# A change to a kernel

A Trainium2 kernel in Tile for eight cores. Each change is traced through the code before it is run; then its result is given, and at the end why.

## The inputs

From the reference program:

~~~python
kernel_name = 'mk_conv_seq_d1_conv_nhwc256_f00ea6'
~~~

The reference program's inputs, by name, type and shape, before any split over the cores:

~~~text
x: bfloat16 [16, 64, 64, 256]
L0_conv_qkv_w: bfloat16 [256, 768]
L0_conv_qkv_b: bfloat16 [768]
L0_conv_proj_w: bfloat16 [256, 256]
L0_conv_proj_b: bfloat16 [256]
L0_conv_n1_w: bfloat16 [256]
L0_conv_n1_b: bfloat16 [256]
L0_conv_n2_w: bfloat16 [256]
L0_conv_n2_b: bfloat16 [256]
L0_conv_mlp_w1: bfloat16 [256, 512]
L0_conv_mlp_b1: bfloat16 [512]
L0_conv_mlp_w2: bfloat16 [512, 256]
L0_conv_mlp_b2: bfloat16 [256]
~~~

## The kernel

This version passes the check below.

~~~python
import math
import ml_dtypes
import numpy as np
import concourse.bass as bass
import concourse.tile as tile
from concourse import mybir
from concourse.libnrt import ArmIdentity
from concourse.kernels.custom_comms.operand import get_peer_info
BF = mybir.dt.bfloat16
F32 = mybir.dt.float32
U16 = mybir.dt.uint16
ACT = mybir.ActivationFunctionType
ALU = mybir.AluOpType
POOL = mybir.EngineType.Pool
SP = mybir.EngineType.SP
NARM = 512
Q0 = [0, 9, 18, 27, 36, 45, 54]
QN = [9, 9, 9, 9, 9, 9, 10]
K0 = [0, 8, 17, 26, 35, 44, 53]
STYPE = [0, 1, 1, 1, 1, 1, 2]
SCALE = 32 ** -0.5
BIG = -30000.0
LIFT = 24.0
def input_shard_spec():
    return {"x": (("core_a", "core_b", "hbm"), None, None, None)}
def _rel(s, i):
    return min(max(i - 1, 0), 61) - K0[s]
def _runs(s):
    step = 3 if QN[s] == 9 else 2
    return [list(range(b, b + step)) for b in range(0, 6, step)] + [[6]]
def _mask_tables():
    left = np.zeros((128, 128), np.float32)
    for r in range(9):
        for a in range(11):
            for b in range(11):
                if not (r <= a <= r + 2):
                    left[r, a * 11 + b] = BIG
                if not (r <= b <= r + 2):
                    left[9 + r, a * 11 + b] = BIG
    left[18] = LIFT / SCALE
    offs = {}
    cols = []
    o = 0
    for ty, s in ((0, 0), (1, 1), (2, 6)):
        for blocks in _runs(s):
            offs[(ty, blocks[0])] = o
            for i in range(Q0[s], Q0[s] + QN[s]):
                for blk, j in [(b, j) for b in blocks for j in range(Q0[b], Q0[b] + QN[b])]:
                    v = np.zeros(32, np.float32)
                    v[_rel(s, i)] = 1.0
                    v[9 + _rel(blk, j)] = 1.0
                    v[18] = 1.0
                    cols.append(v)
                    o += 1
    right = np.stack(cols, axis=1)
    l4 = np.zeros((128, 128), np.float32)
    r4 = np.zeros((128, o), np.float32)
    for g in range(4):
        l4[32 * g:32 * g + 32] = left[:32]
        r4[32 * g:32 * g + 32] = right
    return l4, r4, offs, o
def kernel(tc, ins, outs):
    nc = tc.nc
    I = {k.replace("L0_conv_", ""): v for k, v in ins.items()}
    x2d = I["x"].rearrange("b h w c -> (b h w) c")
    out2d = outs[0].rearrange("b h w c -> (b h w) c")
    l4, r4, moffs, mtot = _mask_tables()
    l4_d = nc.inline_tensor(l4.astype(ml_dtypes.bfloat16), name="mask_left")
    r4_d = nc.inline_tensor(r4.astype(ml_dtypes.bfloat16), name="mask_right")
    eye_d = nc.inline_tensor(np.eye(128, dtype=np.float32), name="eye128")
    log2pa = {}
    for k in range(NARM):
        a = ArmIdentity(k, n=NARM)
        log2pa[(a.node_id_4, a.logical)] = a.pa
    from contextlib import ExitStack
    es = ExitStack()
    with es:
        sb = lambda name, bufs: es.enter_context(tc.sbuf_pool(name=name, bufs=bufs))
        order = ExitStack()
        order.enter_context(tc.manual_schedule(engines={mybir.EngineType.Activation, mybir.EngineType.PE}))
        cp = sb("const", 1)
        xp = sb("xp", 16)
        hp = sb("hp", 1)
        h1p = sb("h1p", 3)
        h2p = sb("h2p", 4)
        qkp = sb("qkp", 2)
        vp = sb("vp", 2)
        dp = es.enter_context(tc.tile_pool(name="dp", bufs=1, space=bass.MemoryType.DRAM))
        pp = sb("pp", 2)
        rp = sb("rp", 2)
        tp = sb("tp", 2)
        up = sb("up", 3)
        gp = sb("gp", 3)
        op = sb("op", 2)
        mp = sb("mp", 1)
        sp = sb("sp", 2)
        psS = es.enter_context(tc.psum_pool(name="psS", bufs=1))
        psO = es.enter_context(tc.psum_pool(name="psO", bufs=1))
        psW = es.enter_context(tc.psum_pool(name="psW", bufs=3))
        xT = [[xp.tile([128, 2, 512], BF, name=f"xT{i}_{j}", tag="xT") for j in range(8)] for i in range(2)]
        def load(img):
            for j in range(8):
                nc.sync.dma_start_transpose(xT[img][j][:], x2d[img * 4096 + j * 512: img * 4096 + (j + 1) * 512, :])
        def const(shape, dt, name):
            return cp.tile(shape, dt, name=name)
        wqkv_raw = gp.tile([128, 2, 768], BF, name="wqkv_raw", tag="G")
        w1_raw = gp.tile([128, 2, 512], BF, name="w1_raw", tag="G")
        wp_raw = gp.tile([128, 2, 256], BF, name="wp_raw", tag="G")
        wqkv = const([128, 2, 768], BF, "wqkv")
        wp = const([128, 2, 256], BF, "wp")
        w1 = const([128, 2, 512], BF, "w1")
        w2 = const([128, 4, 256], BF, "w2")
        vecs = const([128, 18], BF, "vecs")
        vecf = const([128, 18], F32, "vecf")
        b1c = const([128, 4], BF, "b1c")
        stats = const([128, 32], F32, "stats")
        nstat = [0]
        def stat():
            nstat[0] += 1
            return {"accum_out": stats[:, nstat[0] - 1:nstat[0]]} if nstat[0] <= 32 else {}
        b2b = const([128, 2, 256], BF, "b2b")
        ident = const([128, 128], BF, "ident")
        ml = const([128, 128], BF, "ml")
        mr = const([128, mtot], BF, "mr")
        ones = const([128, 32], BF, "ones")
        qkb = const([128, 2], F32, "qkb")
        pbe = const([128, 2], F32, "pbe")
        b1e = const([128, 4], F32, "b1e")
        vbb = const([128, 2], BF, "vbb")
        SET = "natural_log_exp_and_others"
        def load(img, js):
            for j in js:
                nc.sync.dma_start_transpose(xT[img][j][:], x2d[img * 4096 + j * 512: img * 4096 + (j + 1) * 512, :])
        nc.scalar.preload_act_table_set(SET)
        with nc.allow_non_contiguous_dma("small vectors"):
            vec = lambda nm, c, n, q: q.dma_start(vecs[:, c:c + n], I[nm].rearrange("(m p) -> p m", p=128))
            load(0, range(2))
            vec("n1_w", 0, 2, nc.scalar)
            nc.sync.dma_start(wqkv_raw[:], I["qkv_w"].rearrange("(k p) m -> p k m", p=128))
            vec("n1_b", 2, 2, nc.scalar)
            vec("qkv_b", 8, 6, nc.scalar)
            load(0, range(2, 4))
            nc.sync.dma_start(ml[:], l4_d[:])
            nc.sync.dma_start(mr[:], r4_d[:])
            load(0, range(4, 8))
            vec("n2_w", 4, 2, nc.gpsimd)
            vec("n2_b", 6, 2, nc.gpsimd)
            vec("proj_b", 14, 2, nc.gpsimd)
            nc.gpsimd.dma_start(ident[:], eye_d[:])
            nc.sync.dma_start(wp_raw[:], I["proj_w"].rearrange("(k p) m -> p k m", p=128))
            nc.sync.dma_start(w1_raw[:], I["mlp_w1"].rearrange("(k p) m -> p k m", p=128))
            nc.sync.dma_start(w2[:], I["mlp_w2"].rearrange("(k p) m -> p k m", p=128))
            nc.sync.dma_start(b1c[:], I["mlp_b1"].rearrange("(m p) -> p m", p=128))
            for t in range(2):
                nc.sync.dma_start(b2b[:, t, :], I["mlp_b2"][:].partition_broadcast(128))
        load(1, range(8))
        nc.vector.memset(ones[:], 2.0 ** -68)
        def fold0():
            nc.vector.tensor_copy(vecf[:, 0:4], vecs[:, 0:4])
            nc.vector.tensor_copy(vecf[:, 8:14], vecs[:, 8:14])
            for k in range(2):
                nc.vector.tensor_scalar(wqkv[:, k, 0:512], wqkv_raw[:, k, 0:512], vecf[:, k:k + 1], None, op0=ALU.mult)
                nc.vector.tensor_scalar(wqkv[:, k, 512:768], wqkv_raw[:, k, 512:768], vecf[:, k:k + 1], 2.0 ** -64, op0=ALU.mult, op1=ALU.mult)
        def fold_bias(dst, w, m, src, add):
            pb = psW.tile([128, 512], F32, name="pw", tag="w")
            for k in range(2):
                nc.tensor.matmul(pb[:, 0:1], w[:, k, m * 128:(m + 1) * 128], src[k], start=(k == 0), stop=(k == 1))
            nc.vector.tensor_tensor(dst, pb[:, 0:1], add, op=ALU.add)
        def fold1():
            n1b = [vecs[:, 2 + k:3 + k] for k in range(2)]
            for m in range(2):
                fold_bias(qkb[:, m:m + 1], wqkv_raw, m, n1b, vecf[:, 8 + m:9 + m])
            for m in range(2):
                fold_bias(vbb[:, m:m + 1], wqkv_raw, 4 + m, n1b, vecf[:, 12 + m:13 + m])
        def fold2():
            nc.vector.tensor_scalar(wp[:], wp_raw[:], 2.0 ** -68, None, op0=ALU.mult)
            nc.vector.tensor_copy(vecf[:, 4:8], vecs[:, 4:8])
            nc.vector.tensor_copy(vecf[:, 14:16], vecs[:, 14:16])
            for k in range(2):
                nc.vector.tensor_scalar(w1[:, k, :], w1_raw[:, k, :], vecf[:, 4 + k:5 + k], None, op0=ALU.mult)
            for m in range(2):
                fold_bias(pbe[:, m:m + 1], wp_raw, m, [vbb[:, k:k + 1] for k in range(2)], vecf[:, 14 + m:15 + m])
            for m in range(4):
                fold_bias(b1e[:, m:m + 1], w1_raw, m, [vecs[:, 6 + k:7 + k] for k in range(2)], b1c[:, m:m + 1])
        class Asinh:
            def __init__(self, dst, src, before=None, sq=None, mul=None):
                self.dst, self.src, self.before = dst, src, before
                self.sq, self.mul = sq or nc.gpsimd, mul or nc.gpsimd
            def prep(self):
                if self.before:
                    self.before()
                self.u = up.tile([128, 2, 512], F32, name="u", tag="u")
                self.sq.tensor_tensor(self.u[:], self.src[:], self.src[:], op=ALU.mult)
            def ln(self):
                nc.scalar.activation(self.u[:], self.u[:], ACT.Ln, bias=1.0)
            def p1(self):
                self.ln()
                self.root()
            def root(self):
                u, x = self.u, self.src
                nc.scalar.activation(u[:], u[:], ACT.Exp, scale=0.5)
                sg = tp.tile([128, 2, 512], BF, name="sg", tag="sg")
                nc.vector.tensor_scalar(sg[:].bitcast(U16), x[:].bitcast(U16), 0x7FFF, None, op0=ALU.bitwise_and)
                nc.vector.tensor_tensor(u[:], sg[:], u[:], op=ALU.add)
            def p2(self):
                u, x = self.u, self.src
                sg = tp.tile([128, 2, 512], BF, name="sn", tag="sn", bufs=3)
                d = self.dst()
                L = tp.tile([128, 2, 512], BF, name="L", tag="L")
                nc.scalar.activation(L[:], u[:], ACT.Ln)
                nc.vector.tensor_scalar(sg[:].bitcast(U16), x[:].bitcast(U16), 0x8000, 0x3F80, op0=ALU.bitwise_and, op1=ALU.bitwise_or)
                v = lambda t: t[:].rearrange("p k (r c) -> p k r c", c=64)
                self.mul.tensor_tensor(d, v(L), v(sg), op=ALU.mult)
        big = lambda nm: hp.tile([128, 64, 2, 64], BF, name=nm)
        Qi, Ki = big("Qi"), big("Ki")
        H1 = {}
        Vd = [dp.tile([4096, 256], BF, name=f"Vd{i}") for i in range(2)]
        A = [big("A")] * 2
        H2 = {}
        G = {}
        def chunk_out(store, img, j, pool, nm):
            def make():
                store[img, j] = h = pool.tile([128, 2, 512], BF, name=nm, tag=nm)
                return h[:].rearrange("p k (r c) -> p k r c", c=64)
            return make
        def a1(img, j, sq=None, mul=None):
            return Asinh(chunk_out(H1, img, j, h1p, "h1"), xT[img][j], sq=sq, mul=mul)
        def proj(img, j):
            for m in range(2):
                ps = psW.tile([128, 512], F32, name="pw", tag="w")
                for hh in range(2):
                    nc.tensor.matmul(ps[:].rearrange("p (r c) -> p r c", c=64), wp[:, hh, m * 128:(m + 1) * 128],
                                     A[img][:, 8 * j:8 * j + 8, hh, :], start=(hh == 0), stop=(hh == 1))
                xt = xT[img][j]
                nc.vector.scalar_tensor_tensor(xt[:, m, :], ps[:], pbe[:, m:m + 1], xt[:, m, :], op0=ALU.add, op1=ALU.add, **stat())
        def a2(img, j, sq=None, mul=None):
            return Asinh(chunk_out(H2, img, j, h2p, "h2"), xT[img][j], before=lambda: proj(img, j), sq=sq, mul=mul)
        def qkv(img, j):
            h = H1[img, j]
            Vst = vp.tile([128, 4, 256], BF, name="Vst", tag="Vst")
            def vproj(i):
                ps = psW.tile([128, 512], F32, name="pw", tag="w")
                for t in range(2):
                    for k in range(2):
                        nc.tensor.matmul(ps[:, t * 256:(t + 1) * 256], h[:, k, (2 * i + t) * 128:(2 * i + t + 1) * 128],
                                         wqkv[:, k, 512:768], start=(k == 0), stop=(k == 1))
                if j < 2 and img == 0:
                    nc.scalar.activation(Vst[:, 2 * i:2 * i + 2, :], ps[:].rearrange("p (t c) -> p t c", t=2), ACT.Copy)
                else:
                    nc.vector.tensor_copy(Vst[:, 2 * i:2 * i + 2, :], ps[:].rearrange("p (t c) -> p t c", t=2))
                if i == 1:
                    nc.sync.dma_start(Vd[img][j * 512:(j + 1) * 512, :].rearrange("(t p) c -> p t c", p=128), Vst[:])
            def proj_to(dst, m, bias):
                ps = psW.tile([128, 512], F32, name="pw", tag="w")
                for k in range(2):
                    nc.tensor.matmul(ps[:], wqkv[:, k, m * 128:(m + 1) * 128], h[:, k, :], start=(k == 0), stop=(k == 1))
                d = dst[:, 8 * j:8 * j + 8, m % 2, :]
                p = ps[:].rearrange("p (r c) -> p r c", c=64)
                if bias:
                    nc.vector.tensor_scalar(d, p, qkb[:, m:m + 1], None, op0=ALU.add)
                else:
                    nc.vector.tensor_copy(d, p)
            return [lambda: vproj(0), lambda: vproj(1), lambda: proj_to(Ki, 2, False), lambda: proj_to(Ki, 3, False),
                    lambda: proj_to(Qi, 0, True), lambda: proj_to(Qi, 1, True)]
        def windows(img, s):
            Kt = qkp.tile([128, 2, 7, 121], BF, name="Kt", tag="K")
            Vt = vp.tile([128, 7, 256], BF, name="Vt", tag="V")
            vd = Vd[img][:].rearrange("(r c) d -> r c d", c=64)
            for b in range(7):
                nc.sync.dma_start(Vt[:121, b, :], vd[K0[s]:K0[s] + 11, K0[b]:K0[b] + 11, :])
            for b in range(7):
                nc.gpsimd.tensor_copy(Kt[:, :, b, :].rearrange("p k (r c) -> p k r c", c=11),
                                      Ki[:, K0[s]:K0[s] + 11, :, K0[b]:K0[b] + 11].rearrange("p r k c -> p k r c"))
            return head_groups(img, s, (Kt, Vt))
        class HG:
            def __init__(self, img, s, blocks, hhs, QKV):
                self.img, self.s, self.blocks, self.hhs = img, s, blocks, hhs
                self.Kt, self.Vt = QKV
                self.nr = QN[s]
                self.w = sum(QN[b] for b in blocks)
                self.n = self.nr * self.w
                self.shift = None
                self.m = self.n * len(hhs)
            def block(self, t, b):
                o = Q0[b] - Q0[self.blocks[0]]
                return t.rearrange("p (r c) -> p r c", c=self.w)[:, :, o:o + QN[b]]
            def at(self, t, hh, g):
                o = self.hhs.index(hh) * self.n
                return t[:121, g, o:o + self.n]
            def true_max(self):
                n, nr = self.n, self.nr
                self.shift = mp.tile([128, 256], BF, name="shift", tag="shift")
                ones_row = mp.tile([128, 128], BF, name="ones_row", tag="ones_row")
                nc.vector.memset(ones_row[:], 1.0)
                self.ones_row = ones_row
                for e, hh in enumerate(self.hhs):
                    for b in self.blocks:
                        w = QN[b]
                        nq = nr * w
                        Qp = mp.tile([128, 100], BF, name="Qp", tag="Qp")
                        nc.vector.tensor_copy(Qp[:, :nq].rearrange("p (r c) -> p r c", c=w),
                                              Qi[:, Q0[self.s]:Q0[self.s] + nr, hh, Q0[b]:Q0[b] + w])
                        mo = moffs[(STYPE[self.s], self.blocks[0])]
                        mrb = self.block(mr[:, mo:mo + n], b)
                        sh = self.block(self.shift[:, e * n:e * n + n], b)
                        Mp = mp.tile([128, 100], BF, name="Mp", tag="Mp")
                        nc.vector.tensor_copy(Mp[:, :nq].rearrange("p (r c) -> p r c", c=w), mrb)
                        for g in range(4):
                            rows = slice(32 * g, 32 * g + 32)
                            ps = psW.tile([128, 512], F32, name="pw", tag="w")
                            nc.tensor.matmul(ps[:nq, :121], Mp[32 * g:32 * g + 19, :nq], ml[32 * g:32 * g + 19, :121],
                                             start=True, stop=False, tile_position=(32 * g, 0))
                            nc.tensor.matmul(ps[:nq, :121], Qp[rows, :nq], self.Kt[rows, hh, b, :],
                                             start=False, stop=True, tile_position=(32 * g, 0))
                            top = mp.tile([128, 1], F32, name="top", tag="top")
                            nc.vector.tensor_reduce(top[:nq], ps[:nq, :121], axis=mybir.AxisListType.X, op=ALU.max)
                            nc.vector.tensor_scalar(top[:nq], top[:nq], -LIFT / SCALE, None, op0=ALU.add)
                            neg = mp.tile([128, 32], BF, name="neg", tag="neg")
                            nc.vector.tensor_scalar(neg[:nq, :], ones[:nq, :], top[:nq, 0:1], -(2.0 ** 68), op0=ALU.mult, op1=ALU.mult)
                            pt = psW.tile([128, 512], F32, name="pw", tag="w")
                            nc.tensor.matmul(pt[rows, :nq], neg[:nq, :], ident[:nq, :nq], start=True, stop=True, tile_position=(0, 32 * g))
                            nc.vector.tensor_copy(sh[rows], pt[rows, :nq].rearrange("p (r c) -> p r c", c=w))
            def scores(self):
                n, nr = self.n, self.nr
                mo = moffs[(STYPE[self.s], self.blocks[0])]
                self.S = S = psS.tile([128, 4, 512], F32, name="S", tag="S")
                for hh in self.hhs:
                    for g in range(4):
                        nc.tensor.matmul(self.at(S, hh, g), ml[32 * g:32 * g + 19, :121], mr[32 * g:32 * g + 19, mo:mo + n],
                                         start=True, stop=False, tile_position=(32 * g, 0))
                    if self.shift is not None:
                        o = self.hhs.index(hh) * n
                        for g in range(4):
                            nc.tensor.matmul(self.at(S, hh, g), self.ones_row[32 * g:32 * g + 1, :121],
                                             self.shift[32 * g:32 * g + 1, o:o + n], start=False, stop=False, tile_position=(32 * g, 0))
                    for b in self.blocks:
                        w = QN[b]
                        for g in range(4):
                            nc.tensor.matmul(self.block(self.at(S, hh, g), b),
                                             self.Kt[32 * g:32 * g + 32, hh, b, :],
                                             Qi[32 * g:32 * g + 32, Q0[self.s]:Q0[self.s] + nr, hh, Q0[b]:Q0[b] + w],
                                             start=False, stop=(b == self.blocks[-1]), tile_position=(32 * g, 0))
            def exp(self):
                self.P = P = pp.tile([128, 4, 243], BF, name="P", tag="P")
                nc.scalar.activation(P[:121, :, :self.m], self.S[:121, :, :self.m], ACT.Exp, scale=SCALE)
            def pv(self):
                n, P = self.n, self.P
                self.O = O = psO.tile([128, 512], F32, name="O", tag="O")
                for e, hh in enumerate(self.hhs):
                    for g in range(4):
                        nc.tensor.matmul(O[32 * g:32 * g + 32, 256 + e * n:256 + e * n + n], ones[:121, :32], self.at(P, hh, g),
                                         start=True, stop=True, tile_position=(0, 32 * g))
                for e, hh in enumerate(self.hhs):
                    for b in self.blocks:
                        w = QN[b]
                        for g in range(4):
                            nc.tensor.matmul(self.block(O[32 * g:32 * g + 32, e * n:e * n + n], b),
                                             self.Vt[:121, b, hh * 128 + 32 * g:hh * 128 + 32 * g + 32],
                                             self.block(self.at(P, hh, g), b),
                                             start=True, stop=True, tile_position=(0, 32 * g))
            def norm_ln(self):
                n = self.n * len(self.hhs)
                self.r = rp.tile([128, 256], F32, name="r", tag="r")
                nc.scalar.activation(self.r[:, :n], self.O[:, 256:256 + n], ACT.Ln)
            def norm(self):
                self.norm_ln()
                self.norm_out()
            def norm_out(self):
                n, nr, s, O, r = self.n * len(self.hhs), self.nr, self.s, self.O, self.r
                nc.scalar.activation(r[:, :n], r[:, :n], ACT.Exp, scale=-1.0)
                rows = A[self.img][:, Q0[s]:Q0[s] + nr]
                c0 = Q0[self.blocks[0]]
                for e, hh in enumerate(self.hhs):
                    src = lambda t: t[:, e * self.n:(e + 1) * self.n].rearrange("p (r c) -> p r c", c=self.w)
                    nc.vector.scalar_tensor_tensor(rows[:, :, hh, c0:c0 + self.w], src(r), 2.0 ** 64, src(O), op0=ALU.mult, op1=ALU.mult)
        def head_groups(img, s, QKV):
            *runs, last = _runs(s)
            return [HG(img, s, run, [hh], QKV) for hh in range(2) for run in runs] + [HG(img, s, last, [0, 1], QKV)]
        def mlp1(img, j):
            g = gp.tile([128, 4, 512], BF, name="G", tag="G")
            h2 = H2[img, j]
            for m in range(4):
                if m == 3:
                    ps = psO.tile([128, 512], F32, name="O", tag="O")
                else:
                    ps = psW.tile([128, 512], F32, name="pw", tag="w")
                for k in range(2):
                    nc.tensor.matmul(ps[:], w1[:, k, m * 128:(m + 1) * 128], h2[:, k, :], start=(k == 0), stop=(k == 1))
                nc.scalar.activation(g[:, m, :], ps[:], ACT.Gelu, bias=b1e[:, m:m + 1])
            G[img, j] = g
        def gelu_batch(chunks):
            nc.scalar.preload_act_table_set("gelu_and_others")
            for img, j in chunks:
                mlp1(img, j)
            nc.scalar.preload_act_table_set(SET)
        opened = []
        OT = {}
        def open_send():
            st = sp.tile([128, 7, 1024], BF, name="st", tag="st")
            cm = tc.collective(replica_groups=[list(range(8))], shared_outs=[st[:]], sems=1, alternate_barrier_sems=True)
            opened.append((cm, cm.__enter__(), st))
        def mlp2(img, j, i):
            if i == 0:
                open_send()
                OT[img, j] = op.tile([128, 1024], BF, name="ot", tag="ot")
            ot = OT[img, j]
            g, xt = G[img, j], xT[img][j]
            ps = psW.tile([128, 512], F32, name="pw", tag="w")
            for t in range(2):
                tt = 2 * i + t
                for k in range(4):
                    nc.tensor.matmul(ps[:, t * 256:(t + 1) * 256], g[:, k, tt::4], w2[:, k, :], start=(k == 0), stop=False)
                for c in range(2):
                    nc.tensor.matmul(ps[:, t * 256 + c * 128:t * 256 + (c + 1) * 128],
                                     xt[:, c, tt::4], ident[:], start=False, stop=(c == 1))
            nc.vector.tensor_tensor(ot[:, i * 512:(i + 1) * 512], ps[:], b2b[:].rearrange("p t c -> p (t c)"), op=ALU.add)
            if i == 1:
                send(img, j * 512, ot)
        def send(img, tok, ot):
            dst = lambda q: out2d[(q * 2 + img) * 4096 + tok:(q * 2 + img) * 4096 + tok + 512, :].rearrange("(p t) c -> p (t c)", t=4)
            cm, cc, st = opened.pop()
            sem = cc.sems[0]
            for arm in tc.SwitchCoreId([POOL, SP], n=NARM):
                r = arm.logical % 8
                base = arm.logical - r
                root = log2pa[(arm.node_id_4, base)]
                if r != 0:
                    pi = get_peer_info(arm.pa, root)
                    cc.remote_dma(st[:, r - 1, :], ot[:], remote_sem=sem, pid=pi.peer_pid,
                                  routing_id=pi.peer_routing_id, dma_engine_mask=pi.peer_dma_mask)
                else:
                    tot = sum(bin(get_peer_info(log2pa[(arm.node_id_4, base + q)], arm.pa).peer_dma_mask).count("1") for q in range(1, 8))
                    cc.wait_entry_barrier(synchronizes=[st[:]])
                    cc.wait_inc(sem, tot, acquire=[st[:]])
                    nc.sync.dma_start(dst(0), ot[:])
                    for q in range(1, 8):
                        nc.sync.dma_start(dst(q), st[:, q - 1, :])
            cm.__exit__(None, None, None)
        V = nc.vector
        au = [a1(0, j, V, V) for j in range(2)] + [a1(0, j) for j in (2, 3)]
        with tc.manual_schedule(engines={mybir.EngineType.DVE}):
            au[0].prep()
            au[0].ln()
            au[1].prep()
            au[0].root()
            au[1].ln()
            au[1].root()
            fold0()
            au[0].p2()
            au[1].p2()
            w0, w1_ = qkv(0, 0), qkv(0, 1)
            fold1()
            for w in (w0[2], w0[0], w0[3], w0[1], w1_[2], w1_[0], w1_[3], w1_[1], w0[4], w1_[4], w0[5], w1_[5]):
                w()
            cur = windows(0, 0)
            cur[0].scores()
            fold2()
        au[2].prep()
        au[2].ln()
        au[2].root()
        au[3].prep()
        au[2].p2()
        parts = {}
        def qkv_part(c, i):
            if i == 0:
                parts[c] = qkv(c // 8, c % 8)
            parts[c][i]()
        plan_a2 = {1 + j: [(0, j)] for j in range(6)}
        plan_a2[7] = [(0, 6), (0, 7)]
        for j in range(6):
            plan_a2[8 + j] = [(1, j)]
        gelu_after = {3: [(0, 0), (0, 1), (0, 2)], 6: [(0, 3), (0, 4), (0, 5)], 7: [(0, 6), (0, 7)],
                      10: [(1, 0), (1, 1), (1, 2)], 12: [(1, 3), (1, 4)]}
        pcs = []
        prev = None
        pend = None
        ahead = a1(0, 4)
        ahead.prep()
        for g in range(14):
            img, s = divmod(g, 7)
            after, wq = [], []
            for c in ([2, 3] if g == 0 else [g + 3] if g < 6 else [9, 10] if g == 6 else [g + 4]):
                if c < 16:
                    wq += [lambda c=c, i=i: qkv_part(c, i) for i in range(6)]
            N = len(cur)
            pos = [0, 1, 2, 3, 4] if N == 5 else [0, 1, 2, 4, 6]
            fills = [[] for _ in range(N)]
            mine = [a2(i, j, nc.vector, nc.vector if g in gelu_after or g == 13 else None) for i, j in plan_a2.get(g, [])]
            extra = a1(1, 3) if g == 6 else None
            u1, ahead = ahead, None
            if g == 0:
                fills[0] += [au[3].ln, au[3].root]
                fills[2] += [au[3].p2, u1.ln, u1.root]
                fills[4] += [u1.p2]
                u1 = None
            elif u1:
                fills[pos[0]] += [u1.ln, u1.root]
            if pend:
                fills[pos[1]].append(pend.p2)
            pend = None
            if len(mine) == 2:
                fills[pos[2]] += [mine[0].ln, mine[0].root]
                fills[pos[3]] += [u1.p2, mine[1].ln, mine[1].root]
                fills[pos[4]].append(mine[0].p2)
                pend = mine[1]
            else:
                if u1:
                    fills[pos[2]].append(u1.p2)
                if mine:
                    fills[3] += [mine[0].ln, mine[0].root]
                    pend = mine[0]
                if extra:
                    fills[4] += [extra.ln, extra.root]
                    fills[6] += [extra.p2]
            wslots = [[] for _ in range(N)]
            for i, w in enumerate(wq):
                wslots[[0, 0, 1, 1, 2, 2, 3, 3, 3, 4, 4, 4][i] if g == 0 else [1, 1, 2, 2, 3, 3, 4, 4, 5, 5, 6, 6][i]].append(w)
            quota = -(-len(pcs) // (min([b for b in gelu_after if b >= g], default=13) - g + 1))
            want = min(quota, 4)
            for i in range(N):
                hg = cur[i]
                hg.exp()
                if i == (3 if g == 0 else 5 if g == 6 else 1) and g < 13:
                    after = windows(*divmod(g + 1, 7))
                if i + 1 < N:
                    cur[i + 1].scores()
                elif after:
                    after[0].scores()
                if prev:
                    prev.norm_ln()
                if prev and fills[i]:
                    fills[i].pop(0)()
                if prev:
                    prev.norm_out()
                for f in fills[i]:
                    f()
                for w in wslots[i][:1]:
                    w()
                hg.pv()
                prev = hg
                for w in wslots[i][1:]:
                    w()
                if i <= 1 and len(mine) > i:
                    mine[i].prep()
                for _ in range(i in {0: (), 1: (3,), 2: (0, 3), 3: (0, 1, 3), 4: (1, 2, 3, 4) if N == 7 else (0, 1, 2, 3)}[want]):
                    if pcs and quota > 0:
                        mlp2(*pcs.pop(0))
                        quota -= 1
                if extra and i == 2:
                    extra.prep()
                c = g + 5 if g < 6 else g + 6
                if i == pos[3] and c < 16:
                    ahead = a1(c // 8, c % 8)
                    ahead.prep()
            while pcs and (g == 13 or g in gelu_after):
                mlp2(*pcs.pop(0))
            cur = after
            if g in gelu_after or g == 13:
                prev.norm()
                prev = None
            if g in gelu_after:
                if pend:
                    pend.p2()
                pend = None
                gelu_batch(gelu_after[g])
                pcs += [(im, j, i) for im, j in gelu_after[g] for i in range(2)]
        okm = const([128, 2, 32], F32, "okm")
        okc = const([128, 8], F32, "okc")
        oks = const([128, 8, 8], F32, "oks")
        one = const([128, 1], F32, "one")
        bad = const([1, 8], mybir.dt.int32, "bad")
        def exchange():
            nc.vector.memset(one[:], 1.0)
            nc.vector.tensor_scalar(okm[:, 0, :], stats[:], 3.0e38, None, op0=ALU.is_le)
            nc.vector.tensor_scalar(okm[:, 1, :], stats[:], -3.0e38, None, op0=ALU.is_ge)
            nc.vector.tensor_reduce(okc[:, 0:1], okm[:].rearrange("p a b -> p (a b)"), axis=mybir.AxisListType.X, op=ALU.add)
            nc.vector.tensor_copy(okc[:, 1:8], okc[:, 0:1].broadcast_to([128, 7]))
            with tc.collective(replica_groups=[list(range(8))], shared_outs=[oks[:]], sems=1, alternate_barrier_sems=True) as cc:
                inc = cc.remote_dma_broadcast_einops(oks[:], okc[:], remote_sem=cc.sems[0], repeat="R p f -> S p R f")
                cc.wait_inc(cc.sems[0], inc, acquire=[oks[:]])
        def decide():
            ps = psW.tile([128, 512], F32, name="pw", tag="w")
            nc.tensor.matmul(ps[0:1, 0:8], one[:], oks[:, :, 0], start=True, stop=True)
            short = mp.tile([1, 8], F32, name="short", tag="short")
            nc.vector.tensor_scalar(short[:], ps[0:1, 0:8], float(128 * 64), None, op0=ALU.is_lt)
            worst = mp.tile([1, 8], F32, name="worst", tag="worst")
            nc.vector.tensor_reduce(worst[:, 0:1], short[:], axis=mybir.AxisListType.X, op=ALU.max)
            nc.vector.tensor_copy(bad[:, 0:1], worst[:, 0:1])
        V = nc.vector
        tail = [a2(1, 6, V, V), a2(1, 7, V, V)]
        pend.p2()
        tail[0].prep()
        gelu_batch([(1, 5)])
        tail[1].prep()
        mlp2(1, 5, 0)
        mlp2(1, 5, 1)
        tail[0].ln()
        tail[0].root()
        tail[1].ln()
        tail[1].root()
        tail[0].p2()
        exchange()
        tail[1].p2()
        nc.scalar.preload_act_table_set("gelu_and_others")
        mlp1(1, 6)
        mlp2(1, 6, 0)
        mlp2(1, 6, 1)
        mlp1(1, 7)
        decide()
        mlp2(1, 7, 0)
        mlp2(1, 7, 1)
        order.close()
        def redo(img):
            nc.scalar.preload_act_table_set(SET)
            for j in range(8):
                xr = op.tile([128, 1024], BF, name="ot", tag="ot")
                t0 = img * 4096 + j * 512
                nc.sync.dma_start(xr[:].rearrange("p (t c) -> p t c", t=4), x2d[t0:t0 + 512, :].rearrange("(t p) c -> p t c", p=128))
                for k in range(2):
                    ps = psW.tile([128, 512], F32, name="pw", tag="w")
                    for t in range(4):
                        nc.tensor.matmul(ps[:, t * 128:(t + 1) * 128], xr[:, t * 256 + k * 128:t * 256 + (k + 1) * 128], ident[:],
                                         start=True, stop=True)
                    nc.vector.tensor_copy(xT[img][j][:, k, :], ps[:])
                u = a1(img, j)
                u.prep()
                u.p1()
                u.p2()
                for w in qkv(img, j):
                    w()
            for s in range(7):
                for hg in windows(img, s):
                    hg.true_max()
                    hg.scores()
                    hg.exp()
                    hg.pv()
                    hg.norm()
            for j in range(8):
                u = a2(img, j)
                u.prep()
                u.p1()
                u.p2()
                gelu_batch([(img, j)])
                mlp2(img, j, 0)
                mlp2(img, j, 1)
        flag = nc.values_load(bad[0:1, 0:1], min_val=0, max_val=1)
        with tc.If(flag):
            with tc.manual_schedule(engines={mybir.EngineType.Activation}):
                for img in range(2):
                    redo(img)
~~~

## The check

Each version is built for the chip and then run in the instruction-level simulator with its race detector on. The run must end, and the outputs must be finite and agree with the reference within bounds. A version can fail by a data race, a semaphore race, a deadlock, NaN or inf, wrong values, a read of memory that it has not written, or a refusal by the build. The simulator fills memory that was never written with NaN and refuses most reads of bytes that still belong to an earlier tile. Tile gives a tile its slot at its first write; tiles of one tag take their slots in the order in which the code first writes them, while other ready work may be reordered; a deadlock over slots is found when the kernel is built. The race detector takes semaphore waits and drains, with what follows from them, as order. Queue order serves between TensorE's matmuls and transposes, except in the row-tile case below; on another engine it does not order a compute instruction's write after an earlier compute instruction's read, whatever the distance. It also counts as data races, when nothing orders them, two engines on one PSUM bank and 32-partition quadrant, reads included; two matmuls from different row tiles of one tiling mode into one bank and quadrant; and two Pool instructions in which different Q7 cores both read or both write the same 16 partitions, the cores being counted from each operand's start partition. A wait on an engine's compute instruction covers its earlier compute instructions. Most reads of SBUF or PSUM bytes last written under another tensor's name are refused, padding included.

## Change 1, to the kernel above

~~~diff
--- before.py
+++ after.py
@@ -197,8 +197,12 @@
                 self.ln()
                 self.root()
             def root(self):
+                self.root_exp()
+                self.root_add()
+            def root_exp(self):
+                nc.scalar.activation(self.u[:], self.u[:], ACT.Exp, scale=0.5)
+            def root_add(self):
                 u, x = self.u, self.src
-                nc.scalar.activation(u[:], u[:], ACT.Exp, scale=0.5)
                 sg = tp.tile([128, 2, 512], BF, name="sg", tag="sg")
                 nc.vector.tensor_scalar(sg[:].bitcast(U16), x[:].bitcast(U16), 0x7FFF, None, op0=ALU.bitwise_and)
                 nc.vector.tensor_tensor(u[:], sg[:], u[:], op=ALU.add)
@@ -438,6 +442,7 @@
             cm.__exit__(None, None, None)
         V = nc.vector
         au = [a1(0, j, V, V) for j in range(2)] + [a1(0, j) for j in (2, 3)]
+        au[2].prep()
         with tc.manual_schedule(engines={mybir.EngineType.DVE}):
             au[0].prep()
             au[0].ln()
@@ -448,18 +453,17 @@
             fold0()
             au[0].p2()
             au[1].p2()
+            au[2].ln()
+            au[2].root_exp()
+            au[3].prep()
             w0, w1_ = qkv(0, 0), qkv(0, 1)
             fold1()
             for w in (w0[2], w0[0], w0[3], w0[1], w1_[2], w1_[0], w1_[3], w1_[1], w0[4], w1_[4], w0[5], w1_[5]):
                 w()
             cur = windows(0, 0)
             cur[0].scores()
+            au[2].root_add()
             fold2()
-        au[2].prep()
-        au[2].ln()
-        au[2].root()
-        au[3].prep()
-        au[2].p2()
         parts = {}
         def qkv_part(c, i):
             if i == 0:
@@ -489,7 +493,7 @@
             extra = a1(1, 3) if g == 6 else None
             u1, ahead = ahead, None
             if g == 0:
-                fills[0] += [au[3].ln, au[3].root]
+                fills[0] += [au[2].p2, au[3].ln, au[3].root]
                 fills[2] += [au[3].p2, u1.ln, u1.root]
                 fills[4] += [u1.p2]
                 u1 = None
@@ -514,7 +518,7 @@
                     fills[6] += [extra.p2]
             wslots = [[] for _ in range(N)]
             for i, w in enumerate(wq):
-                wslots[[0, 0, 1, 1, 2, 2, 3, 3, 3, 4, 4, 4][i] if g == 0 else [1, 1, 2, 2, 3, 3, 4, 4, 5, 5, 6, 6][i]].append(w)
+                wslots[[1, 1, 1, 2, 2, 2, 3, 3, 3, 4, 4, 4][i] if g == 0 else [1, 1, 2, 2, 3, 3, 4, 4, 5, 5, 6, 6][i]].append(w)
             quota = -(-len(pcs) // (min([b for b in gelu_after if b >= g], default=13) - g + 1))
             want = min(quota, 4)
             for i in range(N):
~~~

### Trace

1. The diff in order.
 - `root` becomes `root_exp` (ScalarE Exp in place on `u`) plus `root_add` (tag `sg`, two VectorE operations).
 - `au[2].prep()` moves ahead of the DVE-ordered block: tag `u`, read of `xT[0][2]`, Pool.
 - `au[2].ln()`, `au[2].root_exp()` and `au[3].prep()` move in after `au[1].p2()`: ScalarE, and a fourth `u`.
 - `au[2].root_add()` lands between `cur[0].scores()` and `fold2()`, now in VectorE's fixed order.
 - The five lines after the block go, and `au[2].p2` moves into `fills[0]` of g = 0: tags `sn`, `L`, `h1`.
 - The g = 0 slot list becomes `[1,1,1,2,2,2,3,3,3,4,4,4]`: six parts each of chunks 2 and 3, tags `Vst` and `w`, rows of `Qi`, `Ki` and `Vd`.

2. Split of `root`. The old body ran Exp on `u`, then the mask into `sg`, then the add into `u`. `root` now calls both halves in that order, so `p1`, the fills and the tail behave as before. `root_add` fetches `u, x = self.u, self.src` itself. For `au[2]`, `self.u` is set in `prep`, which comes first. Every caller of `root_add` has an earlier `root_exp`: `au[2]` is the only one calling them apart, and its Exp precedes its add in the text. Tile derives the ScalarE-to-VectorE dependency from the access to `u`.

3. Does the early `au[2].prep()` break the `u` slots, with `up = sb("up", 3)`? The order of first writes is now au2 (Pool), au0 (VectorE), au1 (VectorE), au3 (Pool), chunk 4 (Pool), chunk 5.
 - The first three fill three empty slots.
 - au3's needs a release. au0's last reader is `nc.scalar.activation(L[:], u[:], ACT.Ln)` in `au[0].p2()`, earlier in the code and in ScalarE order.
 - Chunk 4's takes au1's, released by `au[1].p2()`.
 - Chunk 5's is written at i = 3 of g = 0 (`i == pos[3]`, N = 5). au2's was last read in `fills[0]` and au3's in `fills[2]`.
 
 No `mine` prep intervenes at g = 0, since `plan_a2` starts at 1. Each reuse therefore waits only on earlier code.

4. Can au0's first write be held behind au2's in a cycle? au2's square needs only `load(0, range(2, 4))`, issued on sync with no compute behind it: `xT` has 16 buffers for 16 tiles, and the `G` tag has three slots for three raw weights. Before that square Pool has only DMA starts and no wait on VectorE. So au0 may at most be scheduled later than before.

5. ScalarE order. It now runs au0 Ln, au1 Ln in `p2`, au2 Ln, au2 Exp, then the four `Vst` copies (`j < 2 and img == 0`), then `hg.exp()`. au2's two activations need Pool's square only. au1's Ln needs VectorE's `au[1].root()`, earlier in the fixed VectorE order. The `Vst` copies need matmuls that depend on `fold0` and the au0/au1 products. None of these waits for something later on ScalarE.

6. VectorE order around `root_add`. Its predecessors are the `qkv` copies; `scores` itself has no VectorE operation. It needs the au2 Exp and an `sg` slot (bufs 2). au0 and au1 took the first two and both were consumed by their adds, so au2 gets a released one. Its successor `fold2` waits for PE matmuls that follow `cur[0].scores()` on PE. Those scores need `Kt`, copied by Pool from `Ki`, which VectorE wrote earlier. Could Pool be stuck behind `au[3].prep()`? That square waits for `xT[0][3]` and for au0's Ln, both independent of `root_add` and `fold2`. The path stays acyclic.

7. `au[2].p2` in `fills[0]`. At g = 0, i = 0, `prev` is None, so `if prev and fills[i]` skips the pop and the loop runs all three entries: au2 `p2`, au3 `ln`, au3 `root`. au2's Ln then reads a `u` after `root_add`. For `L` (bufs 2), au0's tile is released by its multiply. For `sn` (bufs 3), au2 takes the third. `h1` (bufs 3) runs H1[0,0], [0,1], [0,2]; H1[0,3] at i = 2 takes the slot of chunk 0, whose `qkv` was finished in the block. H1[0,4] at i = 4 takes chunk 1's. H1[0,5] at g = 1 needs chunk 2's readers, treated next.

8. Is `H1[0,2]` defined when `qkv` is called? `h = H1[img, j]` raises a KeyError otherwise. `wq` holds lambdas, and the first runs `qkv(0, 2)` at i = 1 under the new list; `fills[0]` stored the tile at i = 0. Had index 0 still meant slot 0, the fills would still come first. Chunk 3: list index 6 is slot 3, and `au[3].p2` is first in `fills[2]`, popped at i = 2 since `prev` is set by then. Defined in both cases.

9. Do the later slots leave the next window with unwritten rows? Chunk 2 covers rows 16 to 23, list indices 0 to 5, slots 1, 1, 1, 2, 2, 2: done by the end of i = 2. `windows(0, 1)` runs at i = 3 and reads `K0[1] = 8` to 18 of `Ki` and `Vd`: chunks 1 and 2. Its `Qi` rows 9 to 17 are read by `after[0].scores()` at i = 4. All are written earlier. Part 1 of chunk 2 performs the `Vd` store at slot 1, before the `Vt` loads. `windows(0, 2)` at g = 1 reads rows 17 to 27, chunks 2 and 3; chunk 3 ends in slot 4 of g = 0. The gap closes at exactly i = 2.

10. PSUM and `Vst`. At i = 1 one part runs before `hg.pv()` and two after; `pw` has three slots and each tile is drained by a VectorE copy placed right behind its matmuls, in code after the DVE-ordered block. PE waits for a copy that waits only on earlier work. `O` has one slot: `prev.norm_out()` reads it before `hg.pv()` writes the next. The `Vst` slots (2) of chunks 0 and 1 are released by their stores. The PSUM page asks that two engines be kept apart by bank and quadrant; the Trainium skill's "PSUM — Partial Sum Buffer" puts that on semaphores, and Tile tracks these accesses by tile, with no new sharing of a bank.

11. Operand legality. The moved instructions keep engine and shape: the Pool square is SBUF to SBUF from partition 0, so its cores keep the same partitions, and `root_add` has both inputs at partition 0. `xT[0][2]` is next overwritten by `proj(0, 2)` at g = 3, well past its readers. Exp, Ln and Copy stay under `SET`.

12. Weighing. No value changes and no slot waits on later code. The riskiest new access is the `Ki`/`Vd` read of rows 16 to 18 at i = 3 after the slot shift, closed by the list entries that end chunk 2 in slot 2. Next is `u`'s reordering, closed by the Ln in `au[0].p2()` ahead of `au[3].prep()`. The forecast is a pass, with a residual doubt about scheduling order across Pool and VectorE for tag `u`.

Verdict before the run: it passes the check (chance of passing: 91 in 100).

### Result

The version passed the check.

## Why change 1 passed

A near version deadlocked:

~~~text
concourse.bass_interp.DeadlockException: Deadlock detected!
Tile pw_281 (needed by I-282, InstMatmult from kernel.py::167) is waiting for a slot of tag 'w' of pool 'psW' (bufs=3); all of that tag's slots are held by pw_269, pw_273, pw_277.
Tile u_236 (needed by I-237, InstTensorTensor from kernel.py::193) is waiting for a slot of tag 'u' (without tag= or offset=, a tile's tag is its name) of pool 'up' (bufs=3); all of that tag's slots are held by u_227, u_229, u_233.
If the tiles on a line above must be live at the same time, raise bufs= for their tag or give some of them another tag.
[cut]
~~~

From that version to this one:

~~~diff
--- before.py
+++ after.py
@@ -444,5 +444,4 @@
         au = [a1(0, j, V, V) for j in range(2)] + [a1(0, j) for j in (2, 3)]
         au[2].prep()
-        au[3].prep()
         with tc.manual_schedule(engines={mybir.EngineType.DVE}):
             au[0].prep()
@@ -457,4 +456,5 @@
             au[2].ln()
             au[2].root_exp()
+            au[3].prep()
             w0, w1_ = qkv(0, 0), qkv(0, 1)
             fold1()
~~~

The weakest place is tag `u`, `up = sb("up", 3)`, once a Pool `prep()` stands ahead of the ordered VectorE block. Here the first writes run au2, au0, au1, au3. The first three find empty slots. au3's waits for au0's, freed by the Ln in `au[0].p2()`; `au[3].prep()` now stands after that, behind `au[2].root_exp()`.

In the near version both `au[2].prep()` and `au[3].prep()` came before the block, so the order was au2, au3, au0, au1. The message says `u_236`, needed by I-237, an InstTensorTensor, lacks a slot held by `u_227`, `u_229` and `u_233`: kernel.py line 193 is the square in `prep()` (the first diff puts the `self.ln()` of `p1` at line 197), and the fourth such square in code order is that of `au[1].prep()`, so au2, au3 and au0 hold the slots. VectorE order is fixed in the block, and `au[1].prep()` precedes `au[0].root()`, which must run before the Ln that frees au0. au2 needs `root_add`, later in that order; au3's `ln` and `root` come after the block, behind au1's Ln in ScalarE's fixed order, and that Ln needs the blocked square. No slot can be freed.

The `pw_281` line is a consequence: likely `fold1`'s fourth `fold_bias`, whose three earlier tiles await VectorE additions queued behind I-237.

The rule, from the description of the check and the message: a tag's tiles are first written in code order, and a tile waits for a free slot; a fixed engine order must not put the release behind the waiter.

The trace in hindsight. Step 3 decided it: it listed the first writes as au2, au0, au1, au3, gave the first three empty slots, and freed au3's by the Ln of `au[0].p2()`. That is the point the near run broke. Step 12 ranked the `Ki`/`Vd` rows above it, though step 9 shows chunk 2 finished at i = 2 and `windows(0, 1)` called at i = 3. The result settles, for the build and the simulator, the doubt left over scheduling across Pool and VectorE for tag `u`; chip behaviour is not run. No step leans on left-out lines.

To carry over. When a tile's first write moves ahead of a block with fixed engine order, recount the tag's first writes in code order against its `bufs`, and check that each slot's release does not stand behind the waiting instruction in that order.
